# A change to a kernel

A Trainium2 kernel in raw Bass. Each change is traced through the code before it is run; then its result is given, and at the end why.

## The inputs

From the reference program:

~~~python
kernel_name = 'mk_hybrid_d1_jaxref_r4_6a0e86'
~~~

The reference program's inputs, by name, type and shape:

~~~text
L0_attn_a_x: float32 [4, 1024, 256]
L0_attn_a_w_qkv: float32 [768, 256]
L0_attn_a_w_gated: float32 [256, 256]
L0_attn_a_w_proj: float32 [256, 256]
L0_attn_a_gn_weight: float32 [256]
L0_attn_a_gn_bias: float32 [256]
L0_attn_b_time_maa_x: float32 [256]
L0_attn_b_time_maa_wkvrg: float32 [5, 256]
L0_attn_b_tm_w1: float32 [256, 160]
L0_attn_b_tm_w2: float32 [5, 32, 256]
L0_attn_b_time_decay: float32 [256]
L0_attn_b_td_w1: float32 [256, 64]
L0_attn_b_td_w2: float32 [64, 256]
L0_attn_b_time_faaaa: float32 [16, 16]
L0_attn_b_Wr: float32 [256, 256]
L0_attn_b_Wk: float32 [256, 256]
L0_attn_b_Wv: float32 [256, 256]
L0_attn_b_Wg: float32 [256, 256]
L0_attn_b_Wo: float32 [256, 256]
L0_attn_b_ln_w: float32 [256]
L0_attn_b_ln_b: float32 [256]
L0_ffn_Wg: float32 [8, 256]
L0_ffn_bg: float32 [8]
L0_ffn_w1: float32 [8, 512, 256]
L0_ffn_w2: float32 [8, 256, 256]
~~~

## The kernel

This version passes the check below. Parts that the changes do not touch are left out, as marked.

~~~python
from contextlib import ExitStack
import concourse.bass as bass
from concourse import mybir
ALU = mybir.AluOpType
ACT = mybir.ActivationFunctionType
F32 = mybir.dt.float32
BF16 = mybir.dt.bfloat16
AX = mybir.AxisListType.X
P = 128
C = 256
KT = C // P
B, T = 4, 1024
TILES = B * T // P
# ... lines 14 to 17 left out
BANK = 512
# ... lines 19 to 36 left out
def retention(nc, d, x, x_loaded, x_stats, w_split):
    with ExitStack() as ctx:
        def sb(name, shape, dt=F32):
            return ctx.enter_context(nc.sbuf_tensor("ret_" + name, shape, dt))
        def ps(name, shape):
            return ctx.enter_context(nc.psum_tensor("ret_" + name, shape, F32))
        def sem(name):
            return ctx.enter_context(nc.semaphore("ret_" + name))
# ... lines 45 to 103 left out
        consts_loaded = sem("consts_loaded")
# ... lines 105 to 135 left out
        x_added = sem("x_added")
# ... lines 137 to 147 left out
        consts = [(causal[:], d["causal"]), (rope_cos[:, 1:, :], d["rope_cos"][:, 1:, :]),
# ... lines 149 to 170 left out
        with nc.Block() as block:
            @block.sync
            def _(sp):
                for b in range(B):
# ... lines 175 to 178 left out
                    if b == 0:
                        for tile, array in first_consts:
                            sp.dma_start(tile, array).then_inc(first_consts_loaded, 16)
                        for tile, array in consts:
                            sp.dma_start(tile, array).then_inc(consts_loaded, 16)
# ... lines 184 to 189 left out
                for n in range(2):
                    load_piece(n)
                for n in range(PIECES):
                    sp.wait_ge(w_low_ready, n + 1)
                    columns = slice(n % 2 * SPLIT, (n % 2 + 1) * SPLIT)
                    sp.dma_start(w_split[n // 2, 0][:, columns], w_high[:, n % 2, :]).then_inc(w_split_stored[n % 2], 16)
                    sp.dma_start(w_split[n // 2, 1][:, columns], w_low[:, n % 2, :]).then_inc(w_split_stored[n % 2], 16)
                    if n + 2 < PIECES:
                        load_piece(n + 2)
                for n in range(2):
# ... lines 200 to 206 stand in the diff
                pool.memset(v_heads[:], 0.0).then_inc(zeroed, 1)
                pool.wait_ge(zeroed, 2)
                def ln_root(b):
                    pool.wait_ge(ln_moments, (b + 1) * MOMENT_STEPS)
                    pool.tensor_tensor(rstd[:], vare[:], expo[:], ALU.pow).then_inc(ln_rstd, 1)
                def sum_rotation(i):
                    pool.wait_ge(rope_parts, (i + 1) * 3)
                    if i >= 2:
                        pool.wait_ge(y_in_psum, i - 1)
                    pool.tensor_tensor(roped[:, i % 2, :], rope_t1[:], rope_t2[:], ALU.add).then_inc(rope_done, 1)
# ... lines 217 to 244 left out
            def _(act):
                def x_transposed(i):
                    act.wait_ge(xt_in_psum, i + 1)
                    act.activation(xnt[:, i % 2, :, :], ps_xt.rearrange("p (k t) -> p k t", k=KT), ACT.Copy) \
                        .then_inc(xnt_ready, 1)
                def y_out(i):
                    b, t = step_of(i)
                    act.wait_ge(y_in_psum, i + 1)
                    act.activation(yt[:, b % 2, :, t * P:(t + 1) * P], ps_y.rearrange("p (k t) -> p k t", k=KT),
                                   ACT.Copy).then_inc(yt_ready, 1)
                def v_out(i):
                    act.wait_ge(v_in_psum, i + 1)
                    act.activation(v[:, i % 2, :], ps_v, ACT.Copy).then_inc(v_ready, 1)
                    for k in range(KT):
                        pairs = v_heads[:, i % 2, k * HPT:(k + 1) * HPT, :]
                        own = bass.AP(pairs.tensor, pairs.offset, [pairs.ap[0], [4 * HD, HPT // 2], [3 * HD, 2], [1, HD]])
                        act.activation(own, ps_v[:, k * P:(k + 1) * P].rearrange("p (n two e) -> p n two e", two=2, e=HD),
                                       ACT.Copy).then_inc(v_ready, 1)
# ... lines 263 to 267 left out
                def qk_out(i):
                    act.wait_ge(qkt_in_psum, i + 1)
                    act.activation(qkt[:, i % 2, :, :], ps_qkt[:].rearrange("p (j t) -> p j t", j=4),
                                   ACT.Copy).then_inc(qkt_ready, 1)
                def split_high(n):
# ... lines 273 to 275 left out
                    act.activation(one_pass(w_high[:, n % 2, :]), w_raw[:, n % 2, :], ACT.Copy).then_inc(w_high_ready, 1)
                def normed(b, n):
# ... lines 278 to 280 left out
                    for k in range(KT):
                        act.activation(ynorm[:, k, n * HALF:(n + 1) * HALF], yt[:, b % 2, k, n * HALF:(n + 1) * HALF],
                                       ACT.Identity, bias=gn_shift[:, k:k + 1], scale=gn_scale[:, k:k + 1]) \
# ... lines 284 to 304 left out
            def _(pe):
# ... lines 306 to 348 left out
                def outputs(i):
# ... lines 350 to 361 left out
                    if i >= 1:
                        pe.wait_ge(yt_ready, i)
                        n_pairs = pairs_before(i + 2)
                        if n_pairs:
                            pe.wait_ge(x_added, n_pairs)
# ... lines 367 to 394 left out
                    for n in range(2):
                        for k in range(KT):
                            mm = pe.matmul(into[:, n * C:(n + 1) * C], ynorm[:, k, (2 * pair + n) * P:(2 * pair + n + 1) * P],
                                           w_proj[:, k, :], start=(k == 0), stop=(k == KT - 1))
                    mm.then_inc(out_in_psum, 1)
                pe.wait_ge(first_consts_loaded, 16 * len(first_consts))
                for i in range(TILES):
                    b, t = step_of(i)
                    transpose_x(i)
                    if i >= 2:
# ... lines 405 to 411 stand in the diff
                        group_mean(b - 1)
                    if b > 0 and t == 3:
                        group_variance(b - 1)
                    if b > 0 and t >= 5:
                        projection(b - 1, t - 5, ps_yp)
                    if i >= 1:
                        scores(i - 1)
                    gate(i)
                    if b > 0 and t == TPB - 1:
                        pe.wait_ge(x_added, b * PAIRS - 1)
# ... lines 422 to 433 left out
            def _(dve):
# ... lines 435 to 535 left out
                def add_out(b, pair, source):
                    dve.wait_ge(out_in_psum, b * PAIRS + pair + 1)
                    two = x[:, b * TPB + 2 * pair:b * TPB + 2 * pair + 2, :]
                    dve.tensor_tensor(two, two, source.rearrange("p (n c) -> p n c", n=2), ALU.add).then_inc(x_added, 1)
                def stats_of_out(b, pair):
                    dve.wait_ge(x_added, b * PAIRS + pair + 1)
                    for n in range(2):
                        i = b * TPB + 2 * pair + n
                        dve.bn_stats(x_stats[:, i, :], x[:, i, :]).then_inc(x_stats_ready, 1)
                ln_statistics(0, range(TPB))
                ln_moments_of(0)
                norm(0)
                dve.wait_ge(first_consts_loaded, 16 * len(first_consts))
# ... lines 549 to 555 stand in the diff
                        norm(i + 1)
                    if t == TPB - 2 and b < B - 1:
                        dve.wait_ge(xn_ready, (b + 1) * TPB)
                        ln_moments_of(b + 1)
                    rotate(i)
                    if b > 0 and t == 3:
                        gn_vare_out(b - 1)
                    if b > 0 and t >= 5:
                        add_out(b - 1, t - 5, ps_yp[:])
                    if i >= 1:
# ... lines 566 to 601 left out
NE = 8
DIGIT = (NE - 1).bit_length()
FF = 256
TOPK = 2
TOKENS = TILES * P
UNROLL = 4
NTILES = -(-(TOPK * TILES + NE - 1) // UNROLL) * UNROLL
LAG = 2
PACKS = LAG + UNROLL + 1
SPILL = TOPK * TOKENS
Y_ROWS = SPILL + NTILES * P
def experts(nc, d, x, ln_stats, w_split, name, xn_rows, y_rows, xs_loaded, ys_stored, home, weight, rec_loaded, out=None):
    with ExitStack() as ctx:
        def sb(n, shape, dt=F32):
            return ctx.enter_context(nc.sbuf_tensor(f"{name}_{n}", shape, dt))
        def ps(n, shape):
            return ctx.enter_context(nc.psum_tensor(f"{name}_{n}", shape, F32))
# ... lines 619 to 622 left out
        CHOICES = TOPK * TILES
# ... lines 624 to 629 left out
        fills, count_f, part_no, spill = (constants[:, at[n]] for n in ("fills", "count", "part_no", "spill"))
# ... lines 631 to 646 left out
        top = sb("top", [P, TOPK, TILES])
        best = sb("best", [P, TOPK, TILES])
# ... lines 649 to 656 left out
        tiles_of = sb("tiles_of", [P, NE])
        tiles_end = sb("tiles_end", [P, NE])
        row_of = sb("row_of", [P, NE])
        place = sb("place", [P, CHOICES])
        place_i = sb("place_i", [P, CHOICES], mybir.dt.int32)
        in_tile_i = sb("in_tile_i", [P, CHOICES], mybir.dt.int32)
        in_tile = sb("in_tile", [P, CHOICES], BF16)
        tile_row = sb("tile_row", [P, CHOICES])
        tile_of = sb("tile_of", [P, CHOICES], BF16)
        choice = sb("choice", [P, NTILES])
# ... lines 667 to 672 stand in the diff
        expert_f = sb("expert_f", [P, LAG + NTILES + 1])
        experts_f = sb("experts_f", [P, NTILES // UNROLL])
        experts_of = sb("experts_of", [P, NTILES // UNROLL], mybir.dt.int32)
        with ExitStack() as stage:
            def stage_sb(n, shape, dt=F32):
                return stage.enter_context(nc.sbuf_tensor(f"{name}_{n}", shape, dt))
            STEP = UNROLL * C
            AT_HOME = HOME // STEP
            xn_rest = stage_sb("xn", [P, TILES // UNROLL - AT_HOME, UNROLL, C])
            xn_of = [home[:, n * STEP:(n + 1) * STEP].rearrange("p (u c) -> p u c", u=UNROLL) if n < AT_HOME
# ... lines 683 to 685 left out
        with ExitStack() as stage:
            at_row = home[:, 0:CHOICES * P // 2].bitcast(BF16).rearrange("p (i t two) -> p i t two", t=P, two=2)
            number = stage_sb("number", [P, 2, CHOICES // 2, NTILES, 2], BF16)
            in_its_tile = stage_sb("in_its_tile", [P, 2, CHOICES // 8, NTILES, 2], BF16)
# ... lines 690 to 695 left out
        BACKS = 3
        if out is not None:
            BACK = TOPK * UNROLL * C
            back_last = sb("back", [P, BACK])
            back = [ap.rearrange("p (s u c) -> p s u c", s=TOPK, u=UNROLL)
# ... lines 701 to 705 left out
        ps_o = ps("ps_o", [P, 2, BANK])
# ... lines 707 to 710 left out
        consts_loaded = sem("consts_loaded")
# ... lines 712 to 723 left out
        route_step = sem("route_step")
# ... lines 725 to 735 left out
        h_in_psum = sem("h_in_psum")
# ... lines 737 to 744 left out
        back_loaded = [sem(f"back_loaded{h}") for h in range(BACKS)]
        x_added = sem("x_added")
        weighted = sem("weighted")
# ... lines 748 to 752 left out
                        for part in range(2) for k in range(KT)]
        act_t_in_bank = ps_a[:, 0:C].rearrange("p (k t) -> p k t", k=KT)
        def xt_in_bank(u):
            return ps_t[:, u % 2, 0:C].rearrange("p (k t) -> p k t", k=KT)
        STEPS = TILES // UNROLL
        ROUNDS = STEPS // 4
        TURNS = NTILES // UNROLL
        GROUPS = 4
        GROUP = CHOICES // GROUPS
# ... lines 762 to 770 stand in the diff
            def _(pool):
                for s in semaphores[0::4]:
                    pool.sem_clear(s)
            @block.sync
            def _(sp):
                for s in semaphores[1::4]:
                    sp.sem_clear(s)
            @block.scalar
            def _(act):
                for s in semaphores[2::4]:
# ... lines 781 to 790 left out
        with nc.Block() as block:
            @block.sync
            def _(sp):
                sp.dma_start(constants[:, 0:width(F_GATE)], d["f_gate"]).then_inc(consts_loaded, 16)
                sp.dma_start(constants[:, width(F_GATE):], d["f_route"]).then_inc(consts_loaded, 16)
                for tile, array in first_loads[:4]:
                    sp.dma_start(tile, array).then_inc(w1_loaded, 16)
                for n in range(STEPS):
                    sp.wait_ge(xn_ready, n + 1)
                    sp.dma_start(xn_rows.rearrange("(i p) c -> p i c", p=P)[:, n * UNROLL:(n + 1) * UNROLL, :],
                                 xn_of[n]).then_inc(xn_stored, 16)
                for tile, array in first_loads[4:]:
                    sp.dma_start(tile, array).then_inc(w1_loaded, 16)
                for tile, array in second_loads:
# ... lines 805 to 817 stand in the diff
                        if n >= BACKS:
# ... lines 819 to 825 stand in the diff
                    sp.wait_ge(out_stored, 16 * STEPS)
                    for h in range(BACKS):
                        sp.wait_ge(back_loaded[h], 16 * TOPK * len(range(h, STEPS, BACKS)))
                sp.wait_ge(w1_loaded, 16 * len(first_loads))
                sp.wait_ge(w2_loaded, 16 * len(second_loads))
            @block.gpsimd
            def _(pool):
                pool.memset(expo[:], -0.5).then_inc(constants_ready, 1)
                pool.memset(ones[:], 1.0).then_inc(constants_ready, 1)
                pool.memset(ones_row[:], 1.0).then_inc(constants_ready, 1)
                pool.memset(expert_f[:], 0.0).then_inc(constants_ready, 1)
                pool.wait_ge(ln_moments, MOMENT_STEPS)
                pool.wait_ge(constants_ready, 4)
# ... lines 839 to 845 stand in the diff
                        if n >= UNROLL:
                            pool.wait_ge(xst_in_psum, n - UNROLL + 1)
                        pool.indirect_dma_start(xs[:, n % UNROLL, :], None, xn_rows[:],
# ... lines 849 to 854 stand in the diff
                                                ys[:, m % UNROLL, :], None).then_inc(ys_stored[m % UNROLL], 16)
            @block.scalar
            def _(act):
                for n in range(STEPS):
                    act.wait_ge(xt_in_psum, n + 1)
                    if n >= 4:
                        act.wait_ge(logits_t_in_psum, n // 4)
                    act.activation(xnt[:, n % 4, :, :], ps_xt[n % 2][:], ACT.Copy).then_inc(xnt_ready, 1)
                    if n % 4 == 3:
                        act.wait_ge(logits_t_in_psum, n // 4 + 1)
                        if n >= 4:
                            act.wait_ge(logits_in_psum, n // 4)
                        act.activation(logits_t[:], ps_l[:], ACT.Copy).then_inc(logits_t_ready, 1)
                act.wait_ge(consts_loaded, 32)
                act.activation(count[:], count_f[:], ACT.Copy).then_inc(casts_ready, 1)
                act.activation(tri[:], tri_f[:], ACT.Copy).then_inc(casts_ready, 1)
                act.activation(number_table[:], count_f[:].unsqueeze(2).to_broadcast([P, P, 2]), ACT.Copy) \
                    .then_inc(table_ready, 1)
                act.wait_ge(route_step, CHOSEN + GAP)
# ... lines 874 to 876 left out
                for g in range(GROUPS):
                    act.wait_ge(tiles_marked, g + 1)
                    act.activation(number[:, 0, g * PAIRS:(g + 1) * PAIRS, :, :], in_its_tile[:, g % 2, :, :, :], ACT.Copy,
                                   scale=part_no[:]) \
                        .then_inc(partition_numbers, 1)
                def silu(n, u):
                    act.wait_ge(h_in_psum, n + 1)
                    act.activation(silu_g[:, u % 2, :], ps_h[:, u % 2, 0:FF], ACT.Silu).then_inc(silu_ready, 1)
                def y_half(n, u):
# ... lines 886 to 888 left out
                    act.activation(ys[:, u, :], ps_o[:, u % 2, 0:C], ACT.Copy).then_inc(y_half_out, 1)
                def act_high(n, u):
                    act.wait_ge(act_t_in_psum, n + 1)
                    act.activation(one_pass(act_t[:, u % 2, 0]), act_t_in_bank, ACT.Copy).then_inc(act_t_high, 1)
                def x_high(n, u):
                    act.wait_ge(xst_in_psum, n + 1)
                    act.activation(one_pass(xst[:, u % 2, 0]), xt_in_bank(u), ACT.Copy).then_inc(xst_high, 1)
# ... lines 896 to 903 left out
                            x_high(n + 2, (u + 2) % UNROLL)
                        if not first or u >= LAG:
                            y_half(n - LAG, (u - LAG) % UNROLL)
                for n in range(2):
                    x_high(n, n)
                for turn in range(TURNS):
                    turn_of_loop(turn)
                act_high(NTILES - 1, UNROLL - 1)
                for u in range(UNROLL - LAG, UNROLL):
                    y_half(NTILES - UNROLL + u, u)
# ... lines 914 to 924 stand in the diff
                def transpose_norm(n):
                    pe.wait_ge(xn_ready, n + 1)
                    if n >= 2:
                        pe.wait_ge(xnt_ready, n - 1)
                    for j in range(UNROLL):
                        for k in range(KT):
                            mm = pe.transpose(ps_xt[n % 2][:, k, j * P:(j + 1) * P],
                                              xn_of[n][:, j, k * P:(k + 1) * P], ident[:])
                    mm.then_inc(xt_in_psum, 1)
                def gate_logits(n):
# ... lines 935 to 942 left out
                def transpose_logits(n):
                    pe.wait_ge(logits_t_ready, n + 1)
                    for j in range(UNROLL):
                        mm = pe.transpose(ps_o[:, n, j * P:(j + 1) * P], logits_t[:, j * P:(j + 1) * P], ident[:])
                    mm.then_inc(logits_in_psum, 1)
                for n in range(STEPS):
# ... lines 949 to 953 left out
                gate_logits(ROUNDS - 1)
                transpose_logits(ROUNDS - 1)
                pe.wait_ge(casts_ready, 2)
                pe.wait_ge(route_step, ROUNDS * CHOSEN)
# ... lines 958 to 960 left out
                for g in range(GROUPS):
# ... lines 962 to 964 left out
                    for j in range(GROUP):
                        mm = pe.matmul(ps_o[:, 0, 0:2 * NTILES], at_row[:, g * PAIRS + j // 2, :, j % 2],
# ... lines 967 to 974 left out
                def hidden(n, u, e):
# ... lines 976 to 981 left out
                    mm.then_inc(h_in_psum, 1)
# ... lines 983 to 988 left out
                def output(n, u, e):
                    if n >= 2:
                        pe.wait_ge(ys_ready, 1 + n - 1)
                    for k in range(KT):
                        w = w2[k][:, bass.ds(e, E_COLUMNS)]
                        pe.matmul(ps_o[:, u % 2, :], one_pass(act_t[:, u % 2, 0, k, :]), one_pass(w),
                                  start=(k == 0), stop=False)
                        mm = pe.matmul(ps_o[:, u % 2, 0:C], one_pass(act_t[:, u % 2, 1, k, :]), one_pass(w[:, 0:C]),
# ... lines 997 to 1004 left out
                def turn_of_loop(turn):
# ... lines 1006 to 1020 left out
                    if last:
                        transpose_act(NTILES - 1, UNROLL - 1)
# ... lines 1023 to 1025 left out
                pe.wait_ge(route_step, EXPERTS_OF)
# ... lines 1027 to 1034 left out
            def _(dve):
                def done(op):
                    op.then_inc(route_step, 1)
                def after(step):
                    dve.wait_ge(route_step, step)
                def each(ap):
                    return ap.unsqueeze(2).to_broadcast([P, TILES, NE])
                def of_half(ap):
                    return ap.unsqueeze(2).to_broadcast([P, TILES // ROUNDS, NE])
                moments(dve, ln_stats, scratch, mean[:], vare[:], ln_moments, 0, C)
                for n in range(STEPS):
                    dve.wait_ge(ln_rstd, n * GROUPS // STEPS + 1)
# ... lines 1047 to 1051 left out
                dve.wait_ge(consts_loaded, 32)
                ranks = rank_of[:].unsqueeze(1).to_broadcast([P, TILES // ROUNDS, NE])
                for n in range(ROUNDS):
                    half = slice(n * TILES // ROUNDS, (n + 1) * TILES // ROUNDS)
                    def after_in_half(step):
                        after(n * CHOSEN + step)
                    dve.wait_ge(logits_in_psum, n + 1)
                    for h in range(4):
                        i = (4 * n + h) * UNROLL
                        op = dve.tensor_tensor(logits[:, i:i + UNROLL, :],
                                               ps_o[:, n, :].rearrange("p (j r) -> p j r", j=UNROLL)[:, :, 32 * h:32 * h + NE],
# ... lines 1063 to 1067 left out
                    done(dve.tensor_tensor(hits[:, half, :], logits[:, half, :], of_half(top[:, 0, half]), ALU.is_equal))
# ... lines 1069 to 1073 left out
                    done(dve.tensor_tensor(first[:, half, :], ranks, of_half(best[:, 0, half]), ALU.is_equal))
# ... lines 1075 to 1080 left out
                    done(dve.tensor_tensor(hits[:, half, :], rest[:, half, :], of_half(top[:, 1, half]), ALU.is_equal))
# ... lines 1082 to 1086 left out
                    done(dve.tensor_tensor(second[:, half, :], ranks, of_half(best[:, 1, half]), ALU.is_equal))
# ... lines 1088 to 1097 left out
                after(RUN)
                done(dve.tensor_tensor(slot[:], running[:], counts, ALU.subtract))
                after(EXCL)
                done(dve.tensor_tensor(slot[:], slot[:], before, ALU.add))
                done(dve.tensor_tensor(over[:], running[:, TILES - 1, :].unsqueeze(2).to_broadcast([P, NE, TILES]),
                                       fills[:].unsqueeze(1).to_broadcast([P, NE, TILES]), ALU.is_gt))
                after(OVER)
                done(dve.tensor_reduce(tiles_of[:], over[:], AX, ALU.add))
                after(TILES_OF)
                done(dve.tensor_tensor_scan(tiles_end[:], ones_row[:, 0:NE], tiles_of[:], 0.0, ALU.mult, ALU.add))
                after(TILES_END)
                done(dve.tensor_tensor(row_of[:], tiles_end[:], tiles_of[:], ALU.subtract))
                after(ROW)
                done(dve.tensor_scalar(row_of[:], row_of[:], float(P), None, ALU.mult))
                after(SHIFT)
                done(dve.tensor_tensor(slot[:], slot[:], row_of[:].unsqueeze(1).to_broadcast([P, TILES, NE]), ALU.add))
                after(PLACED)
                done(dve.tensor_tensor(hits[:], slot[:], first[:], ALU.mult))
                after(HIT1)
                done(dve.tensor_reduce(place[:, 0:TILES], hits[:], AX, ALU.add))
                done(dve.tensor_tensor(rest[:], slot[:], second[:], ALU.mult))
                after(HIT2)
                done(dve.tensor_reduce(place[:, TILES:CHOICES], rest[:], AX, ALU.add))
                after(POS2)
                done(dve.tensor_copy(place_i[:], place[:]))
                after(INTEGER)
                done(dve.tensor_scalar(in_tile_i[:], place_i[:], P - 1, None, ALU.bitwise_and))
                after(MASKED)
                done(dve.tensor_copy(in_tile[:], in_tile_i[:]))
                after(IN_TILE)
                done(dve.tensor_tensor(tile_row[:], place[:], in_tile[:], ALU.subtract))
                after(TILE_ROW)
                done(dve.tensor_scalar(tile_of[:], tile_row[:], 1.0 / P, None, ALU.mult))
                after(TILE_OF)
                dve.wait_ge(table_ready, 1)
                dve.wait_ge(casts_ready, 2)
                dve.wait_ge(xn_stored, 16 * STEPS)
                for g in range(GROUPS):
# ... lines 1136 to 1143 left out
                    dve.tensor_tensor(in_its_tile[:, g % 2, :, :, :], table(NTILES), for_each(tile_of[:], NTILES),
                                      ALU.is_equal).then_inc(tiles_marked, 1)
                    dve.tensor_tensor(at_row[:, pairs, :, :], table(P), for_each(in_tile[:], P), ALU.is_equal) \
                        .then_inc(rows_marked, 1)
                    dve.wait_ge(tiles_marked, g + 1)
                    dve.tensor_tensor(number[:, 1, pairs, :, :], in_its_tile[:, g % 2, :, :, :],
                                      for_each(count[:, 0:CHOICES], NTILES), ALU.mult).then_inc(choice_numbers, 1)
                done(dve.tensor_tensor(passed[:], tiles_end[:].unsqueeze(1).to_broadcast([P, NTILES, NE]),
                                       count_f[:, 0:NTILES].unsqueeze(2).to_broadcast([P, NTILES, NE]), ALU.is_le))
                after(PASSED)
                numbers = expert_f[:, LAG:LAG + NTILES]
                done(dve.tensor_reduce(numbers, passed[:], AX, ALU.add))
                after(EXPERT)
                done(dve.tensor_scalar(numbers, numbers, float(NE - 1), None, ALU.min))
                dve.wait_ge(choices_in_psum, 1)
# ... lines 1159 to 1171 stand in the diff
                    if n == 0:
                        dve.tensor_copy(experts_f[:], digits).then_inc(packing, 1)
                    else:
                        dve.wait_ge(packing, n)
                        dve.scalar_tensor_tensor(experts_f[:], experts_f[:], float(NE), digits, ALU.mult, ALU.add) \
                            .then_inc(packing, 1)
                dve.wait_ge(packing, PACKS)
                done(dve.tensor_copy(experts_of[:], experts_f[:]))
                dve.wait_ge(odds_ready, 1)
                done(dve.tensor_scalar(total[:], odds[:], 1.0, None, ALU.add))
                after(SUM)
                done(dve.reciprocal(weight[:, 0, :], total[:]))
                after(SHARE)
                done(dve.tensor_tensor(weight[:, 1, :], weight[:, 0, :], odds[:], ALU.mult))
# ... lines 1186 to 1197 left out
                def y_out(n, u):
                    dve.wait_ge(y_half_out, n + 1)
                    dve.tensor_tensor(ys[:, u, :], ys[:, u, :], ps_o[:, u % 2, C:2 * C], ALU.add).then_inc(ys_ready, 1)
# ... lines 1201 to 1206 left out
                            act_low(n - 1, (u - 1) % UNROLL)
                        if not last or u + 2 < UNROLL:
                            x_low(n + 2, (u + 2) % UNROLL)
                        if not first or u >= LAG:
                            y_out(n - LAG, (u - LAG) % UNROLL)
                for n in range(2):
                    x_low(n, n)
                for turn in range(TURNS):
                    turn_of_loop(turn)
                act_low(NTILES - 1, UNROLL - 1)
# ... lines 1217 to 1231 stand in the diff
             ("b_td_w2", C), ("b_decay", KT), ("b_w_k", KT * C), ("b_w_r", KT * C), ("b_bonus", KT), ("b_w_v", KT * C),
             ("b_w_g", KT * C), ("b_ln_w", KT), ("b_ln_b", KT), ("b_w_o", KT * C))
B_SHAPES = (("ident", P), ("same_head", P), ("one_of", 4), ("earlier", 64), ("same_in_pair", 2 * HD), ("head_mean", P))
def width(constants):
    return sum(columns for _, columns in constants)
REC_COLUMNS = width(B_WEIGHTS + B_SHAPES)
HOME = REC_COLUMNS + 4 * C
def columns_of(constants):
    return {n: slice(width(constants[:i]), width(constants[:i + 1])) for i, (n, _) in enumerate(constants)}
# ... lines 1241 to 1247 left out
def recurrence(nc, d, x, x_stats, y_rows, home, weight, rec_loaded, name="rec"):
    with ExitStack() as ctx:
        semaphores = []
        def sb(n, shape, dt=F32):
            return ctx.enter_context(nc.sbuf_tensor(f"{name}_{n}", shape, dt))
        def ps(n, shape):
            return ctx.enter_context(nc.psum_tensor(f"{name}_{n}", shape, F32))
# ... lines 1255 to 1322 left out
        core = ps("core", [P, 4, BANK])
# ... lines 1324 to 1389 left out
        x_added = sem("x_added")
# ... lines 1391 to 1425 left out
                    act.sem_clear(s)
            @block.vector
            def _(dve):
                for s in semaphores[3::4]:
                    dve.sem_clear(s)
        with nc.Block() as block:
            @block.sync
            def _(sp):
                for c in range(CHUNKS):
                    if c >= 1:
# ... lines 1436 to 1442 stand in the diff
            @block.gpsimd
            def _(pool):
                pool.memset(expo[:], -0.5).then_inc(first_constants, 1)
                pool.memset(no_token[:], 0.0).then_inc(first_constants, 1)
                pool.wait_ge(first_constants, 2)
                def rstd_of(c):
                    pool.wait_ge(ln_moments, (c + 1) * (MOMENT_STEPS + 1))
                    if c >= 1:
                        pool.wait_ge(xn_ready, c * CT)
                    pool.tensor_tensor(rstd[:], vare[:], expo[:], ALU.pow).then_inc(ln_rstd, 1)
# ... lines 1453 to 1514 left out
            def _(act):
                def norm(c):
                    act.wait_ge(ln_rstd, 2 * (c + 1))
                    for i in range(CT):
                        act.activation(xn[:, i, :], x[:, c * CT + i, :], ACT.Identity, bias=offset[:, i:i + 1],
                                       scale=rstd[:, i:i + 1]).then_inc(xn_ready, 1)
                def tokens(c):
# ... lines 1522 to 1527 left out
                    act.activation(xnt[:, :, 0:1], last, ACT.Copy).then_inc(first_column, 1)
                    act.wait_ge(first_column, c + 1)
                    act.wait_ge(xt_in_psum, c + 1)
                    act.activation(xnt[:, :, 1:TC + 1].rearrange("p k (i t) -> p i k t", i=2),
                                   even[:].rearrange("p i (k t) -> p i k t", k=KT), ACT.Copy).then_inc(xnt_ready, 1)
# ... lines 1533 to 1541 left out
                def decay_of(c):
# ... lines 1543 to 1549 left out
                    act.activation(w[1][:], w[1][:], ACT.Exp, scale=-1.0).then_inc(decay_ready, 1)
                def k_out(c):
                    act.wait_ge(k_in_psum, c + 1)
                    act.activation(k[:], even[:], ACT.Copy).then_inc(k_ready, 1)
                def r_out(c):
                    act.wait_ge(r_in_psum, c + 1)
                    act.activation(r[:], even[:], ACT.Copy).then_inc(r_ready, 1)
                def v_out(c):
                    act.wait_ge(v_in_psum, c + 1)
                    act.activation(v[:].rearrange("p i c -> p (i c)"), odd_columns, ACT.Copy).then_inc(v_ready, 1)
                def v_heads_out(c):
                    act.wait_ge(v_ready, c * 2 + 1)
                    act.activation(own_columns(v_flat, 0, CT * NH),
                                   v[:].rearrange("p i (n two e) -> p (i n) two e", two=2, e=HD), ACT.Copy).then_inc(v_ready, 1)
                def vt_out(c):
                    act.wait_ge(vt_in_psum, c + 1)
                    act.activation(vt[:].rearrange("p k (h t) -> p (k h) t", h=2), core[:, :, 0:Y0], ACT.Copy).then_inc(vt_ready, 1)
# ... lines 1567 to 1580 left out
                def root(c):
                    act.wait_ge(log_ready, c + 1)
                    act.activation(square[:], square[:], ACT.Exp, scale=-0.5).then_inc(y_rstd_ready, 1)
                def copy(c, into, source):
                    act.activation(into, source, ACT.Copy).then_inc(k_copied, 1)
                def k8_rest(c):
                    act.wait_ge(chain, c * CHAIN + K4)
                    copy(c, blocks(k_8, 4)[:, :, 1, :], blocks(k, 4)[:, :, 1, :])
                def k12_rest(c):
                    copy(c, blocks(k_12, 8)[:, :, 1, 0:4], blocks(k, 8)[:, :, 1, 0:4])
                def k16_rest(c):
                    act.wait_ge(chain, c * CHAIN + K8)
                    act.wait_ge(k_copied, c * COPIES + K8_REST)
                    copy(c, blocks(k_16, 8)[:, :, 1, :], blocks(k_8, 8)[:, :, 1, :])
                sixteens_of_64 = k_16[:].rearrange("p k (b s i) -> p (k b) s i", s=4, i=16)
                def k32_rest(c):
                    act.wait_ge(chain, c * CHAIN + K16)
                    act.wait_ge(k_copied, c * COPIES + K16_REST)
                    copy(c, k_32[:].rearrange("p k b i -> p (k b) i")[:, :, 16:32], sixteens_of_64[:, :, 1, :])
                def k64_rest(c):
                    copy(c, k_64[:].rearrange("p k (b s i) -> p (k b) s i", s=4, i=16)[:, :, 3, :], sixteens_of_64[:, :, 3, :])
                def parted(into, source):
                    for e in range(HEADS):
                        act.activation(into(e), source, ACT.Copy, scale=one_of[:, e:e + 1]).then_inc(r_parted, 1)
# ... lines 1605 to 1613 left out
                def mult_out(c):
# ... lines 1615 to 1619 left out
                    act.activation(s_mult[:, :, :, 1:SPC + 1], w[64][:].unsqueeze(2).to_broadcast([P, KT, PAIR, SPC]), ACT.Copy) \
                        .then_inc(s_mult_ready, 1)
                def k_rows_out(c):
# ... lines 1623 to 1625 left out
                    act.activation(k_rows.rearrange("p i c -> p (i c)"), even_columns, ACT.Copy).then_inc(k_rows_ready, 1)
                def y_raw(c, i):
# ... lines 1628 to 1635 left out
                    act.activation(y[:, :, i * P:(i + 1) * P].rearrange("p k (h t) -> p h k t", h=2),
                                   core[:, :, own].rearrange("p (h k) t -> p h k t", k=KT), ACT.Copy).then_inc(y_out, 1)
# ... lines 1638 to 1696 left out
            def _(pe):
# ... lines 1698 to 1728 left out
                def deltas_wv_0(c):
                    if c >= 2:
                        pe.wait_ge(x_added, c - 1)
# ... lines 1732 to 1875 left out
                def transpose_k(c):
# ... lines 1877 to 1880 left out
                    else:
                        pe.wait_ge(x_added, c)
# ... lines 1883 to 2010 left out
            def _(dve):
                def step(op):
                    op.then_inc(chain, 1)
                def after(c, position):
                    dve.wait_ge(chain, c * CHAIN + position)
                def decay_product(c, n):
                    if n == 1:
                        dve.wait_ge(decay_ready, c + 1)
                    else:
                        after(c, {2: W2, 4: W4, 8: W8, 16: W16, 32: W32}[n])
# ... lines 2021 to 2035 left out
                def to_twos(c):
                    after(c, NEAR_1)
# ... lines 2038 to 2042 left out
                    after(c, K2)
                    step(dve.tensor_tensor(pairs[:, :, 0:1], fours(r)[:, :, 2:3], fours(k)[:, :, 0:1], ALU.mult))
                    after(c, R2)
# ... lines 2046 to 2052 left out
                def to_fours(c):
                    after(c, NEAR_3)
                    raise_k(c, 2, blocks(k, 2)[:, :, 0, :], blocks(k, 2)[:, :, 0, :])
                    raise_r(c, 2)
                def k_to_eights(c):
                    after(c, K4)
# ... lines 2059 to 2061 left out
                def k_to_twelves(c):
                    after(c, K8)
# ... lines 2064 to 2073 left out
                def r_to_sixteens(c):
                    after(c, R8)
                    raise_r(c, 8)
                k_32_first = k_32[:].rearrange("p k b i -> p (k b) i")
                def k_to_32(c):
                    after(c, W16)
# ... lines 2080 to 2085 left out
                def k_to_64(c):
                    after(c, K32)
# ... lines 2088 to 2092 left out
                def r_to_64(c):
                    after(c, R32)
# ... lines 2095 to 2187 left out
                def add_out(c):
                    dve.wait_ge(out_in_psum, c + 1)
                    own = x[:, c * CT:(c + 1) * CT, :].rearrange("p i c -> p (i c)")
                    dve.tensor_tensor(own, own, even_columns, ALU.add).then_inc(x_added, 1)
                def stats_of_out(c):
                    dve.wait_ge(x_added, c + 1)
                    for i in range(c * CT, (c + 1) * CT):
                        dve.bn_stats(x_stats[:, i, :], x[:, i, :]).then_inc(x_stats_ready, 1)
                def add_ys(c, part):
# ... lines 2197 to 2199 left out
                    for i in range(part % 2 * CT // 2, (part % 2 + 1) * CT // 2):
                        own = x[:, c * CT + i, :]
                        share = weight[:, part // 2, c * CT + i:c * CT + i + 1]
# ... lines 2203 to 2300 left out
def _shape_constants():
    import numpy as np
    f = np.float32
    half = np.arange(0, HD, 2, dtype=f)
    inv_freq = (f(1.0) / f(10000.0) ** (half / f(HD))).astype(f)
    t = np.arange(T, dtype=f)
    freqs = np.repeat((t[:, None] * inv_freq[None, :]).astype(f), 2, axis=1)
    scale_vec = (half + f(0.4 * HD)) / f(1.4 * HD)
    power = (t - T // 2) / f(512.0)
    scale = np.repeat(scale_vec[None, :].astype(np.float64) ** power[:, None], 2, axis=1)
    cos, sin = np.cos(freqs).astype(np.float64), np.sin(freqs).astype(np.float64)
    sin[:, 0::2] *= -1.0
    gamma = (f(1.0) - f(2.0) ** (f(-5.0) - np.arange(NH, dtype=f))).astype(np.float64)
    decay = gamma[None, :, None] ** np.arange(T, dtype=np.float64)[:, None, None]
    both = []
    for wave in (cos, sin):
        q = decay * (wave * scale)[:, None, :] * HD ** -0.5
        k = (wave / scale)[:, None, :] / decay
        table = np.concatenate([q.reshape(T, C), k.reshape(T, C)], axis=1)
        both.append(np.ascontiguousarray(table.reshape(TPB, P, 2 * C).transpose(1, 0, 2)).astype(f))
    i = np.arange(P)
    head = i // HD
    same = (head[:, None] == head[None, :]).astype(f)
    out = {
        "rope_cos": both[0], "rope_sin": both[1], "ident": np.eye(P, dtype=f),
        "causal": (i[None, :] >= i[:, None]).astype(f),
        "par_of": (head[:, None] % 2 == np.arange(2)[None, :]).astype(f),
        "one_of": (head[:, None] % 4 == np.arange(4)[None, :]).astype(f),
        "same_in_pair": (head[:, None] % 2 == np.arange(2 * HD)[None, :] // HD).astype(f),
        "head_mean": (same / f(HD)).astype(f),
        "same_head": same,
        "earlier": (i[:, None] % 64 // 4 < np.arange(64)[None, :] // 4).astype(f),
# ... lines 2333 to 2335 left out
def _packed(constants, arrays):
    import numpy as np
    parts = [np.asarray(arrays[n]).reshape(arrays[n].shape[0], columns) for n, columns in constants]
    return np.concatenate([np.concatenate([a, np.zeros((P - a.shape[0], a.shape[1]), a.dtype)]) for a in parts], axis=1)
def _laid_out(i):
    import numpy as np
    i = {k: np.asarray(v) for k, v in i.items()}
# ... lines 2343 to 2350 left out
    out = {
# ... lines 2352 to 2355 left out
        "f_w_gate": np.tile(rows(i["L0_ffn_Wg"].T), 32 // NE), "f_b_gate": np.broadcast_to(i["L0_ffn_bg"], (P, NE)),
# ... lines 2357 to 2361 left out
        "b_tm_w2": b["tm_w2"][maps[:-1]].reshape(-1, C), "b_tm_w2_g": np.tile(b["tm_w2"][maps[-1]], (2, 1)),
        "b_decay": column(b["time_decay"]), "b_td_w1": np.tile(rows(b["td_w1"]), 2),
        "b_td_w2": np.tile(b["td_w2"], (2, 1)),
# ... lines 2365 to 2370 left out
    out["b_weights"] = _packed(B_WEIGHTS, out)
    alone = [n for n in out if n not in [c for c, _ in F_GATE + B_WEIGHTS]]
    return {k: np.ascontiguousarray(out[k]) for k in alone}
def _route_constants():
    import numpy as np
    f = np.float32
    i = np.arange(P)
    out = {
        "ident": np.eye(P, dtype=f), "tri": (i[:, None] < i[None, :]).astype(f),
        "rank_of": np.broadcast_to(NE - np.arange(NE, dtype=f), (P, NE)).copy(),
# ... lines 2381 to 2387 stand in the diff
          "L0_attn_a_gn_bias", "L0_attn_b_time_maa_x", "L0_attn_b_time_maa_wkvrg", "L0_attn_b_tm_w1",
          "L0_attn_b_tm_w2", "L0_attn_b_time_decay", "L0_attn_b_td_w1", "L0_attn_b_td_w2", "L0_attn_b_time_faaaa",
          "L0_attn_b_Wr", "L0_attn_b_Wk", "L0_attn_b_Wv", "L0_attn_b_Wg", "L0_attn_b_Wo", "L0_attn_b_ln_w",
          "L0_attn_b_ln_b", "L0_ffn_Wg", "L0_ffn_bg", "L0_ffn_w1", "L0_ffn_w2"]
def program(nc, d, out):
    xn_rows = nc.dram_tensor("xn_rows", (TOKENS, C), F32, kind="Internal").ap()
    y_rows = nc.dram_tensor("y_rows", (Y_ROWS, C), F32, kind="Internal").ap()
    w_split = nc.dram_tensor("w_split", (3 * KT, 2, P, 2 * SPLIT), F32, kind="Internal").ap()
    with ExitStack() as ctx:
        x = ctx.enter_context(nc.sbuf_tensor("x", [P, TILES, C], F32))
# ... lines 2398 to 2401 left out
        weight = ctx.enter_context(nc.sbuf_tensor("weight", [P, TOPK, TILES], F32))
# ... lines 2403 to 2405 left out
        experts(nc, d, x, x_stats, w_split, "ffn1", xn_rows, y_rows, *moves["ffn1"], home, weight, rec_loaded)
        recurrence(nc, d, x, x_stats, y_rows, home, weight, rec_loaded)
        experts(nc, d, x, x_stats, w_split, "ffn2", xn_rows, y_rows, *moves["ffn2"], home, weight, rec_loaded, out=out)
def kernel(**inputs):
    import numpy as np
# ... lines 2411 to 2418 left out
    return np.ascontiguousarray(got.results[0]["out"].transpose(1, 0, 2)).reshape(B, T, C)
~~~

## The check

Each version is built for the chip and then run in the instruction-level simulator with its race detector on. The run must end, and the outputs must be finite and agree with the reference within bounds. A version can fail by a data race, a semaphore race, a deadlock, NaN or inf, wrong values, a read of memory that it has not written, or a refusal by the build. The simulator fills memory that was never written with NaN and refuses most reads of bytes that still belong to an earlier tile.

## Change 1, to the kernel above

~~~diff
--- before.py
+++ after.py
@@ -200,7 +200,7 @@
                     sp.wait_ge(w_split_stored[n], 16 * PIECES)
                 sp.wait_ge(x_loaded, 16 * B)
                 sp.wait_ge(first_consts_loaded, 16 * len(first_consts))
-                sp.wait_ge(consts_loaded, 32)
+                sp.wait_ge(consts_loaded, 16 * len(consts))
             @block.gpsimd
             def _(pool):
                 pool.memset(expo[:], -0.5).then_inc(zeroed, 1)
@@ -405,7 +405,7 @@
                         outputs(i - 2)
                     project(i)
                     if i == TPB - 1:
-                        pe.wait_ge(consts_loaded, 32)
+                        pe.wait_ge(consts_loaded, 16 * len(consts))
                     if b > 0 and t in (2, 3, 5, 6, 7):
                         pe.wait_ge(yt_ready, i - 1)
                     if b > 0 and t == 2:
@@ -549,7 +549,7 @@
                 for i in range(TILES):
                     b, t = step_of(i)
                     if i == 1:
-                        dve.wait_ge(consts_loaded, 32)
+                        dve.wait_ge(consts_loaded, 16 * len(consts))
                     if i >= 2 and (i - 2) % TPB < TPB - 1:
                         add_state(i - 2)
                     if i + 1 < TILES:
@@ -667,6 +667,8 @@
         choice_at = sb("choice_at", [P, NTILES])
         second_at = sb("second_at", [P, NTILES])
         spill_at = sb("spill_at", [P, NTILES])
+        y_at = sb("y_at", [P, NTILES])
+        second_y_at = sb("second_y_at", [P, NTILES])
         from_row = sb("from_row", [P, NTILES], mybir.dt.uint32)
         to_row = sb("to_row", [P, NTILES], mybir.dt.uint32)
         passed = sb("passed", [P, NTILES, NE])
@@ -762,9 +764,9 @@
         PAIRS = GROUP // 2
         (TOP1, EQ1, RANK1, BEST1, FIRST, REST, TOP2, EQ2, RANK2, BEST2, SECOND, GAP, CHOSEN) = range(1, 14)
         (RUN, EXCL, SLOT, OVER, TILES_OF, TILES_END, ROW, SHIFT, PLACED, HIT1, POS1, HIT2, POS2,
-         INTEGER, MASKED, IN_TILE, TILE_ROW, TILE_OF, PASSED, EXPERT, CLAMP, HUNDREDS, CHOICE, SECOND_AT, SPILL_AT, CHOICE_AT,
-         FROM_ROW, TO_ROW, EXPERTS_OF, SUM, SHARE, SHARE2) = range(ROUNDS * CHOSEN + 1,
-                                                                                     ROUNDS * CHOSEN + 33)
+         INTEGER, MASKED, IN_TILE, TILE_ROW, TILE_OF, PASSED, EXPERT, CLAMP, HUNDREDS, CHOICE, Y_AT, SECOND_AT, CHOICE_AT,
+         FROM_ROW, SPILL_AT, SECOND_Y_AT, Y_SCALED, Y_SUM, TO_ROW, EXPERTS_OF, SUM, SHARE, SHARE2) = range(ROUNDS * CHOSEN + 1,
+                                                                                                          ROUNDS * CHOSEN + 37)
         starts_at_one = [xst_ready, act_ready, act_t_ready, ys_ready]
         with nc.Block() as block:
             @block.gpsimd
@@ -805,13 +807,14 @@
                     sp.dma_start(tile, array).then_inc(w2_loaded, 16)
                 if out is None:
                     sp.wait_ge(choices_in_psum, 1)
+                    sp.wait_ge(h_in_psum, 2 * UNROLL)
                     sp.dma_start(home[:, 0:width(B_WEIGHTS)], d["b_weights"]).then_inc(rec_loaded, 16)
                     sp.dma_start(home[:, width(B_WEIGHTS):REC_COLUMNS], d["b_shapes"]).then_inc(rec_loaded, 16)
                 for u in range(UNROLL):
                     sp.wait_ge(ys_stored[u], 16 * TURNS)
                 def store_out(n):
                     tiles = slice(n * UNROLL, (n + 1) * UNROLL)
-                    sp.wait_ge(x_added, TOPK * (n + 1))
+                    sp.wait_ge(x_added, (UNROLL + 1) * (n + 1))
                     sp.dma_start(out[:, tiles, :], x[:, tiles, :]).then_inc(out_stored, 16)
                 if out is not None:
                     for n in range(STEPS):
@@ -819,7 +822,7 @@
                             store_out(n - BACKS)
                         for s in range(TOPK):
                             sp.dma_start(back[n % BACKS][:, s, :, :],
-                                         y_rows[s * TOKENS:(s + 1) * TOKENS, :].rearrange("(i p) c -> p i c", p=P)
+                                         y_rows[s * TOKENS:(s + 1) * TOKENS, :].rearrange("(p i) c -> p i c", p=P)
                                          [:, n * UNROLL:(n + 1) * UNROLL, :]).then_inc(back_loaded[n % BACKS], 16)
                     for n in range(STEPS - BACKS, STEPS):
                         store_out(n)
@@ -839,7 +842,7 @@
                 for g in range(GROUPS):
                     part = slice(g * TILES // GROUPS, (g + 1) * TILES // GROUPS)
                     pool.tensor_tensor(rstd[:, part], vare[:, part], expo[:, part], ALU.pow).then_inc(ln_rstd, 1)
-                pool.wait_ge(route_step, TO_ROW)
+                pool.wait_ge(route_step, FROM_ROW)
                 pool.wait_ge(xn_stored, 16 * STEPS)
                 for n in range(NTILES + 2 * UNROLL):
                     if n < NTILES:
@@ -849,6 +852,8 @@
                                                 bass.IndirectOffsetOnAxis(ap=from_row[:, n:n + 1], axis=0)) \
                             .then_inc(xs_loaded[n % UNROLL], 16)
                     m = n - 2 * UNROLL
+                    if m == 0:
+                        pool.wait_ge(route_step, TO_ROW)
                     if m >= 0:
                         pool.wait_ge(ys_ready, 1 + m + 1)
                         pool.indirect_dma_start(y_rows[:], bass.IndirectOffsetOnAxis(ap=to_row[:, m:m + 1], axis=0),
@@ -914,11 +919,10 @@
                 act.wait_ge(route_step, SHARE2)
                 for n in range(STEPS if out is not None else 0):
                     act.wait_ge(back_loaded[n % BACKS], (n // BACKS + 1) * 16 * TOPK)
-                    for s in range(TOPK):
-                        for j in range(UNROLL):
-                            returned = back[n % BACKS][:, s, j, :]
-                            act.activation(returned, returned, ACT.Copy,
-                                           scale=weight[:, s, n * UNROLL + j:n * UNROLL + j + 1]).then_inc(weighted, 1)
+                    for j in range(UNROLL):
+                        returned = back[n % BACKS][:, 1, j, :]
+                        act.activation(returned, returned, ACT.Copy,
+                                       scale=weight[:, 1, n * UNROLL + j:n * UNROLL + j + 1]).then_inc(weighted, 1)
             @block.tensor
             def _(pe):
                 pe.wait_ge(consts_loaded, 32)
@@ -1159,13 +1163,20 @@
                 done(dve.tensor_scalar(choice_at[:], ps_o[:, 0, NTILES:2 * NTILES], float(P), None, ALU.mult))
                 after(HUNDREDS)
                 done(dve.tensor_tensor(choice[:], choice_at[:], ps_o[:, 0, 0:NTILES], ALU.add))
+                done(dve.scalar_tensor_tensor(y_at[:], choice_at[:], 1.0 / (P * TILES), ps_o[:, 0, 0:NTILES], ALU.mult, ALU.add))
                 after(CHOICE)
                 done(dve.tensor_scalar(second_at[:], choice[:], float(TOKENS), float(TOKENS), ALU.is_gt, ALU.mult))
-                done(dve.scalar_tensor_tensor(spill_at[:], choice[:], 0.0, spill[:], ALU.is_equal, ALU.mult))
+                after(Y_AT)
                 done(dve.tensor_scalar(choice_at[:], choice[:], 1.0, 0.0, ALU.subtract, ALU.max))
                 after(CHOICE_AT)
                 done(dve.tensor_tensor(from_row[:], choice_at[:], second_at[:], ALU.subtract))
-                done(dve.tensor_tensor(to_row[:], choice_at[:], spill_at[:], ALU.add))
+                done(dve.scalar_tensor_tensor(spill_at[:], choice[:], 0.0, spill[:], ALU.is_equal, ALU.mult))
+                done(dve.tensor_scalar(second_y_at[:], choice[:], float(TOKENS), float(TOKENS - TILES), ALU.is_gt, ALU.mult))
+                done(dve.tensor_scalar(y_at[:], y_at[:], float(TILES), -float(TILES), ALU.mult, ALU.add))
+                after(Y_SCALED)
+                done(dve.tensor_tensor(y_at[:], y_at[:], second_y_at[:], ALU.add))
+                after(Y_SUM)
+                done(dve.tensor_tensor(to_row[:], y_at[:], spill_at[:], ALU.add))
                 after(CLAMP)
                 for n, k in enumerate(reversed(range(PACKS))):
                     digits = expert_f[:, k:k + NTILES - UNROLL + 1:UNROLL]
@@ -1217,15 +1228,19 @@
                 for u in range(UNROLL - LAG, UNROLL):
                     y_out(NTILES - UNROLL + u, u)
                 for n in range(STEPS if out is not None else 0):
+                    dve.wait_ge(back_loaded[n % BACKS], (n // BACKS + 1) * 16 * TOPK)
+                    if n == 0:
+                        dve.wait_ge(route_step, SHARE)
+                    for j in range(UNROLL):
+                        i = n * UNROLL + j
+                        dve.scalar_tensor_tensor(x[:, i, :], back[n % BACKS][:, 0, j, :], weight[:, 0, i:i + 1], x[:, i, :],
+                                                 ALU.mult, ALU.add).then_inc(x_added, 1)
                     four = slice(n * UNROLL, (n + 1) * UNROLL)
-                    for s in range(TOPK):
-                        dve.wait_ge(weighted, (n * TOPK + s + 1) * UNROLL)
-                        if s > 0:
-                            dve.wait_ge(x_added, n * TOPK + s)
-                        dve.tensor_tensor(x[:, four, :], x[:, four, :], back[n % BACKS][:, s, :, :], ALU.add) \
-                            .then_inc(x_added, 1)
+                    dve.wait_ge(weighted, (n + 1) * UNROLL)
+                    dve.wait_ge(x_added, n * (UNROLL + 1) + UNROLL)
+                    dve.tensor_tensor(x[:, four, :], x[:, four, :], back[n % BACKS][:, 1, :, :], ALU.add).then_inc(x_added, 1)
                 if out is not None:
-                    dve.wait_ge(x_added, STEPS * TOPK)
+                    dve.wait_ge(x_added, STEPS * (UNROLL + 1))
 F_GATE = (("f_w_gate", KT * 32), ("f_b_gate", NE))
 F_ROUTE = (("ident", P), ("tri", P), ("rank_of", NE), ("fills", TILES), ("count", P), ("part_no", 1), ("spill", NTILES))
 B_WEIGHTS = (("b_maa_x", KT), ("b_tm_w1", KT * 192), ("b_tm_w2", C), ("b_tm_w2_g", C), ("b_maa", 5 * KT), ("b_td_w1", KT * 128),
@@ -1436,7 +1451,7 @@
                         sp.wait_ge(xt_in_psum, c)
                         sp.wait_ge(ys_added, c * 2 * CT)
                     for s, tile in enumerate((xn, second_y)):
-                        sp.dma_start(tile[:], y_rows[s * TOKENS:(s + 1) * TOKENS, :].rearrange("(i p) c -> p i c", p=P)
+                        sp.dma_start(tile[:], y_rows[s * TOKENS:(s + 1) * TOKENS, :].rearrange("(p i) c -> p i c", p=P)
                                      [:, c * CT:(c + 1) * CT, :]).then_inc(ys_loaded, 16)
                 sp.wait_ge(ys_loaded, CHUNKS * 32)
                 sp.wait_ge(rec_loaded, 32)
@@ -2381,7 +2396,7 @@
         "fills": np.broadcast_to(P * np.arange(TILES, dtype=f), (P, TILES)).copy(),
         "count": np.broadcast_to(np.arange(P, dtype=f), (P, P)).copy(),
         "part_no": 1 + np.arange(P, dtype=f)[:, None],
-        "spill": (SPILL + np.arange(NTILES, dtype=f)[None, :] * P + np.arange(P, dtype=f)[:, None]).copy(),
+        "spill": (SPILL + TILES + np.arange(NTILES, dtype=f)[None, :] * P + np.arange(P, dtype=f)[:, None]).copy(),
     }
     return {"f_route": _packed(F_ROUTE, out)}
 _NAMES = ["L0_attn_a_x", "L0_attn_a_w_qkv", "L0_attn_a_w_gated", "L0_attn_a_w_proj", "L0_attn_a_gn_weight",
~~~

### Trace

1. The hunks, in order.
- Retention, three waits (SP tail, PE at `i == TPB - 1`, DVE at `i == 1`): `consts_loaded` target 32 becomes `16 * len(consts)`.
- Experts: new SBUF tensors `y_at` and `second_y_at`, each [128, 72] fp32.
- `route_step` names: new order, range end +37.
- SP: `rec_loaded` loads also wait `h_in_psum >= 8`. `store_out` waits `(UNROLL+1)*(n+1)`. `back` reads `y_rows` as `(p i)`.
- Pool: gathers start at `FROM_ROW`, and `TO_ROW` is waited at `m == 0`.
- ACT: weights only `back[..., 1, ...]`.
- DVE: new row arithmetic (`ps_o` bank 0, `y_at`, `second_y_at`, `spill_at`, `to_row`).
- DVE tail: fused multiply-add for share 0, then one add for share 1.
- Recurrence: `y_rows` read as `(p i)`.
- Host `spill` constant gains `TILES`.

2. Retention waits. `for tile, array in consts: sp.dma_start(tile, array).then_inc(consts_loaded, 16)` runs once, at `b == 0`. The final value is therefore exactly 16 times the list length, whatever the unprinted rest of the list holds. A full count is what the Trainium skill's page on DMA asks for before data counts as landed. Could the DVE wait block SP? The loads are issued before SP waits for weight pieces, and no printed line makes them depend on step i = 1. The target can be reached.

3. Sizes. TILES = 32, TOKENS = 4096, CHOICES = 64, NTILES = ceil(71/4)*4 = 72, SPILL = 8192, Y_ROWS = 8192 + 9216 = 17408. The new tensors add 576 bytes per partition. The total cannot be formed, since many allocations are left out.

4. Step names. RUN to POS2 is 13, INTEGER to CHOICE_AT is 13, FROM_ROW to SHARE2 is 10, so 36. `range(R+1, R+37)` gives 36. The unpack fits.
The order of `done` calls after HUNDREDS is `choice` (CHOICE), `y_at` (Y_AT), `second_at` (SECOND_AT), `choice_at` (CHOICE_AT), `from_row` (FROM_ROW), `spill_at` (SPILL_AT), `second_y_at` (SECOND_Y_AT), scaled `y_at` (Y_SCALED), sum (Y_SUM), `to_row` (TO_ROW). That matches the tuple one for one. EXPERTS_OF follows after packing.

5. Hazards in that chain. Is `choice_at` overwritten while Y_AT reads it? `after(Y_AT)` stands before the overwrite, and it covers the reader CHOICE too. `from_row` reads `choice_at` and `second_at`: `after(CHOICE_AT)` also covers SECOND_AT, one position earlier. `y_at` scaled in place comes after Y_AT. `Y_SUM` reads `y_at` and `second_y_at` behind `after(Y_SCALED)`. `to_row` reads `y_at` and `spill_at` behind `after(Y_SUM)`. Every read is behind a wait that covers it.

6. Operand legality. `scalar_tensor_tensor(y_at, choice_at, ..., ps_o[:, 0, 0:NTILES], ...)` has one PSUM input and one SBUF input. The skill's PSUM page permits one PSUM tensor input on VectorE. Might PE overwrite bank 0 while Y_AT reads it? PE has `pe.wait_ge(route_step, EXPERTS_OF)`, 9 positions after Y_AT and more. In addition, output needs gathered rows, and gathers start at FROM_ROW, also after Y_AT. Ordered.

7. Row arithmetic. For choice j (0..63) of partition p, the matmul gives p+1 in the first half and j in the second. `choice_at` = 128j, `choice` = 128j+p+1. `y_at` = 128j/4096 + p+1 = j/32 + p+1, exact in fp32. Scaled: 32*y - 32 = 32p + j.
- j = 0, p = 0: row 0. j = 31, p = 127: 4064+31 = 4095, `choice` = 4096, not greater than 4096, so nothing is added.
- j = 32, p = 0: `choice` = 4097 > 4096, 32 + 4064 = 4096. j = 63, p = 127: 4064+63+4064 = 8191.
- Empty slot: `choice` = 0, `y_at` = 0 becomes -32, `spill_at` = 8192+32+128n+p, so the row is 8192+128n+p. The largest, n = 71, p = 127, is 17407 < 17408.
Rows are unique, within bounds and never negative in the uint32 output. The spill products are below 2^24.

8. Gather rows. `from_row` keeps its formula: max(choice-1, 0) minus 4096 for second choices, giving tile*128+p. `xn_rows` is still stored as `(i p)`, so this side keeps its layout.

9. Readers of `y_rows`. `"(p i) c -> p i c"` with p = 128 gives row 32p+i for tile i, plus s*4096. That is step 7's row. The two visible reading sites are `back` and the recurrence's `xn`/`second_y`, and both changed. No reader is left on the old layout among the printed lines.

10. Earlier gathers. Does Pool start while something still uses bytes under `xs`? Where `xs` lies is left out. The work that loses its ordering is DVE's SPILL_AT through TO_ROW, on `choice`, `spill`, `y_at`, `second_y_at`, `spill_at`, `to_row`. The printed allocations among these use the function-wide `sb`, not `stage_sb`; `spill` is a slice of `constants`, whose allocation is not shown. The staged `number` and `in_its_tile` uses end before `choices_in_psum`, which DVE waits before HUNDREDS. `xn_stored` is still waited. Packing could already overlap with the gathers before the change.
For scatters, n = 8 gives m = 0: `pool.wait_ge(route_step, TO_ROW)` precedes the first read of `to_row`. DVE needs nothing from Pool's gathers or scatters to reach TO_ROW, so no cycle forms.

11. SP's `h_in_psum >= 8`. `mm.then_inc(h_in_psum, 1)` fires per tile, 72 in all, as ACT's `n + 1` wait confirms. Tile 7 needs weights, issued by SP before this wait, and gathers from Pool. It does not need `home`'s new contents. SP is released, then goes to `ys_stored`. The added wait only delays overwriting `home`.

12. Tail, experts with `out`. Per n, DVE makes 4 increments, then 1. For n = 0 it waits `back_loaded[0] >= 32`, both loads in full, and `route_step >= SHARE`, which covers `weight[:, 0, :]`. It writes `x[:, 0..3, :]`, waits `weighted >= 4` and `x_added >= 4`, and adds share 1: value 5. `store_out(0)` waits 5. For n = 3: `weighted >= 16`, `x_added >= 19`, end 20. For n = 7: 32, 39, 40; the last wait is `8 * 5 = 40`. SP, DVE and ACT agree.

13. Reuse of `back`. Load 3 goes into slot 0 only after `store_out(0)`, at `x_added >= 5`. That covers DVE's reads of both shares and, through `weighted >= 4`, ACT's in-place scaling of share 1. ACT's target is (3//3+1)*32 = 64 for that load, as is DVE's. ACT touches share 1 while DVE touches share 0: disjoint bytes. ACT keeps `SHARE2` before `weight[:, 1]`. Share 0 is scaled exactly once, now on DVE, with a legal [P,1] scalar.

14. Is `x` still being read when DVE writes it earlier than before? `back_loaded` follows SP's `ys_stored[u] >= 16 * TURNS` for all four u, hence all tiles and the normalisation. Stores read only finished tiles, while DVE writes later ones. No overlap.

15. Weighing. No fault emerges from the printed lines. The riskiest new access is Pool's scatter through `to_row`, closed by `pool.wait_ge(route_step, TO_ROW)` at `m == 0`; next is the overwrite of `choice_at`, closed by `after(Y_AT)`. Remaining doubt lies in unseen allocations: 576 more bytes and the placement of `xs`. The forecast is that the version passes.

Verdict before the run: it passes the check (chance of passing: 88 in 100).

### Result

The version passed the check. It also gave the right result on a Trainium2 chip.

## Why change 1 passed

A near version failed with a data race:

~~~text
RaceCondition: Single-core race (core 0)
WRITE(ffn1_choice_at) without proper synchronization with prior op READ(ffn1_choice_at) which is DVE instruction #524, but this WRITE is only synchronized with DVE instructions through #523.
Prior Instruction I-8453 : DVE TensorScalarPtr out=[dt.float32@ffn1_y_at_set:[[72, 128], [1, 72]]] in=[dt.float32@ffn1_choice_at_set:[[72, 128], [1, 72]], 0.000244140625, dt.float32@ffn1_ps_o_set:[[1024, 128], [1, 72]]] op0=AluOpType.mult reverse0=False op1=AluOpType.add reverse1=False apply_transpose=False is_tensor_scalar_addr=False is_scalar_tensor_tensor=True is_tensor_tensor_scan=False negate_second_output=False  update:S[ffn1_route_step]++1
[cut]
~~~

From that version to this one:

~~~diff
--- before.py
+++ after.py
@@ -1167,4 +1167,5 @@
                 after(CHOICE)
                 done(dve.tensor_scalar(second_at[:], choice[:], float(TOKENS), float(TOKENS), ALU.is_gt, ALU.mult))
+                after(Y_AT)
                 done(dve.tensor_scalar(choice_at[:], choice[:], 1.0, 0.0, ALU.subtract, ALU.max))
                 after(CHOICE_AT)
~~~

The easiest place to break is the reuse of `choice_at`. The new op `scalar_tensor_tensor(y_at[:], choice_at[:], 1.0 / (P * TILES), ...)` reads it, and a later `tensor_scalar(choice_at[:], choice[:], 1.0, 0.0, ...)` overwrites it on the same engine. `y_at` is issued after `choice`, so `after(CHOICE)` covers one step too few. The inserted `after(Y_AT)` closes this.

The near version lacks only that line. Its message names the pair's reader: a DVE op with out `ffn1_y_at`, in `ffn1_choice_at`, immediate 0.000244140625, which is 1/4096 = 1/(128·32). It is instruction #524, while the write of `choice_at` is "only synchronized with DVE instructions through #523"; #523 is likely the `choice` op, the one that `after(CHOICE)` waits for.

The rule comes from the message: before a same-engine overwrite on the Vector engine, the race detector wants the write synchronized with the reader itself, here #524, and not only with the instruction before it. The Trainium skill's VectorE page measures a same-engine read-after-write as unsafe without a wait; it does not measure this write-after-read. Whether the near version would harm a chip is not run.

The pre-change kernel had no `y_at` reader. The last reader of `choice_at` before the overwrite was the `choice` op, and `after(CHOICE)` sufficed.

The trace in hindsight. The forecast was right. Step 5 decided it: it asks whether `choice_at` is overwritten while Y_AT reads it and closes that with `after(Y_AT)`, the line whose absence fails the near version.

Recounted: 13 + 13 + 10 = 36 names; EXPERTS_OF is 9 positions after Y_AT; row 127·32 + 63 + 4064 = 8191; largest spill row 8192 + 71·128 + 127 = 17407; `x_added` ends at 8·5 = 40.

Step 3 (the space total) and step 10 (where `xs` and `constants` lie) rested on left-out lines. The passing result settles both for the build and the simulator, and the correct result on the chip supports them there.

To carry over. When a change adds a reader of a buffer that a later op on the same Vector queue overwrites, check that the wait before the overwrite covers the new reader too, and not just the op issued before it.
